# A change to a kernel

A Trainium2 kernel in Tile for eight cores. Each change is traced through the code before it is run; then its result is given, and at the end why.

## The inputs

From the reference program:

~~~python
kernel_name = 'mk_seq_postln_d1_jaxref_r8_bc5ac0'
_drawn_inputs = setup_float32
def setup_float32(seed: int=0):
    np.random.seed(seed)
    _w = jnp.asarray
    def _L0_attn_setup():
        import jax, jax.numpy as jnp
        import numpy as np
        B, S, E, H = (2, 256, 512, 32)
        D = E // H
        ROPE_BASE = 10000.0
        MASK_VAL = -66504.0
        def _rope(x, cos, sin):
            x1, x2 = jnp.split(x, 2, axis=-1)
            return jnp.concatenate([x1 * cos - x2 * sin, x2 * cos + x1 * sin], axis=-1)
        key = jax.random.key(0)
        k1, k2, k3, k4, k5 = jax.random.split(key, 5)
        return {'hidden_states': jax.random.normal(k1, (B, S, E), dtype=jnp.float32), 'qkv_w': jax.random.normal(k2, (E, 3 * E), dtype=jnp.float32) * 0.02, 'qkv_b': jax.random.normal(k3, (3 * E,), dtype=jnp.float32) * 0.02, 'out_w': jax.random.normal(k4, (E, E), dtype=jnp.float32) * 0.02, 'out_b': jax.random.normal(k5, (E,), dtype=jnp.float32) * 0.02}
    _L0_attn_in = _L0_attn_setup()
    def _L0_ffn_setup():
        import jax, jax.numpy as jnp
        import numpy as np
        NUM_EXPERTS = 8
        RANK = 32
        ALPHA = 16.0
        TOP_K = 2
        TEMPERATURE = 1.0
        GAMMA = 0.5
        SOFT_TOPK_TEMP = 0.5
        N_GRAM = 2
        EPS = 1e-06
        key = jax.random.key(0)
        ks = jax.random.split(key, 6)
        d_in, d_out = (512, 512)
        Bsz, T = (4, 256)
        x = jax.random.normal(ks[0], (Bsz, T, d_in), dtype=jnp.float32)
        W = jax.random.normal(ks[1], (d_out, d_in), dtype=jnp.float32) / np.sqrt(d_in)
        b = jax.random.normal(ks[2], (d_out,), dtype=jnp.float32) * 0.01
        A = jax.random.normal(ks[3], (d_in, RANK), dtype=jnp.float32) / np.sqrt(d_in)
        Bmat = jax.random.normal(ks[4], (RANK, d_out), dtype=jnp.float32) * 0.01
        LiMEs = jax.random.normal(ks[5], (NUM_EXPERTS, RANK), dtype=jnp.float32) * 0.1
        return {'x': x, 'W': W, 'b': b, 'A': A, 'Bmat': Bmat, 'LiMEs': LiMEs}
    _L0_ffn_in = _L0_ffn_setup()
    _d = {'L0_attn_hidden_states': _L0_attn_in['hidden_states'], 'L0_attn_qkv_w': _L0_attn_in['qkv_w'], 'L0_attn_qkv_b': _L0_attn_in['qkv_b'], 'L0_attn_out_w': _L0_attn_in['out_w'], 'L0_attn_out_b': _L0_attn_in['out_b'], 'L0_ffn_W': _L0_ffn_in['W'], 'L0_ffn_b': _L0_ffn_in['b'], 'L0_ffn_A': _L0_ffn_in['A'], 'L0_ffn_Bmat': _L0_ffn_in['Bmat'], 'L0_ffn_LiMEs': _L0_ffn_in['LiMEs']}
    _x0 = _d['L0_attn_hidden_states']
    _d['L0_attn_hidden_states'] = jax.random.normal(jax.random.fold_in(jax.random.key(0), 1), (2, 1024, 512), dtype=_x0.dtype)
    del _x0
    return _d
def setup_float32(seed=0):
    import zlib
    import numpy as np
    out = dict(_drawn_inputs(seed))
    spreads = {}
    factors = {'L0_attn_qkv_w': 3.565,
     'L0_attn_qkv_b': 6.16,
     'L0_attn_out_w': 3.141,
     'L0_attn_out_b': 2.971,
     'L0_ffn_b': 8.0,
     'L0_ffn_A': 8.0,
     'L0_ffn_Bmat': 8.0,
     'L0_ffn_LiMEs': 8.0}
    for name, (base, spread) in spreads.items():
        noise = np.random.default_rng([zlib.crc32(name.encode()), seed]).standard_normal(out[name].shape)
        drawn = base * np.exp(spread * noise) if base else spread * noise
        out[name] = jnp.asarray(drawn.astype(out[name].dtype))
    for name, factor in factors.items():
        out[name] = (out[name] * factor).astype(out[name].dtype)
    return out
def setup_inputs():
    return {k: jnp.asarray(v).astype(jnp.bfloat16) for k, v in setup_float32(0).items()}
~~~

## The kernel

This version passes the check below. Parts that the changes do not touch are left out, as marked.

~~~python
import numpy as np
import ml_dtypes
from concourse import mybir, bass
from concourse.libnrt import PhysicalAddress, logical_to_physical_core_id, get_dma_mask_from_physical
from concourse.bass import RemoteDMATransfer, Dst
AF = mybir.ActivationFunctionType
ALU = mybir.AluOpType
AX = mybir.AxisListType
ET = mybir.EngineType
BF = mybir.dt.bfloat16
F32 = mybir.dt.float32
S, E, D = 1024, 512, 16
R, NX = 32, 8
LIM = 1e16
NORM2 = 300.0
def input_shard_spec():
    return {"L0_attn_hidden_states": ("core_a", None, None)}
def np_bf16(a):
    return np.ascontiguousarray(a).astype(ml_dtypes.bfloat16)
def rope_tables():
    f = 1.0 / 10000.0 ** (np.arange(8, dtype=np.float32) / 8.0)
    ang = np.arange(S, dtype=np.float32)[None, :] * f[:, None]
    c, s = np.cos(ang), np.sin(ang)
    cos, sin = np.concatenate([c, c], axis=0), np.concatenate([-s, s], axis=0)
    return np.stack([np.tile(cos, (8, 1)), np.tile(sin, (8, 1))], axis=1)
def pair_matrices():
    i = np.arange(128)
    swap, head = i[:, None] == (i[None, :] ^ 8), i[:, None] // 16 == i[None, :] // 16
    return np.stack([swap.astype(np.float32), head / NORM2], axis=1)
def head_masks():
    i = np.arange(128)
    return np.stack([(i // 16 % 4 == m) for m in range(4)], axis=1).astype(np.float32)
# ... lines 33 to 40 left out
            us += [[(m, 0, kt, 0, 512)] for m in range(4)]
        us += [[(m, 0, b, 0, 512)] for m in range(4)]
        us += [[(m, 0, b + 1, 128, 384), (m, 384, b + 3, 384, 128)] for m in range(4)]
        us += [[(m, 0, b + 2, 256, 256), (m + 1, 256, b + 2, 256, 256)] for m in (0, 2)]
        us += [[(m, 0, b - 1, q0, 256), (m + 1, 256, b - 1, q0, 256)] for q0 in (0, 256) for m in (0, 2)]
    return us
class Kernel:
    def __init__(self, tc, ins, outs):
        self.tc, self.nc, self.ins, self.outs = tc, tc.nc, ins, outs
    def run(self):
        tc, nc, ins = self.tc, self.nc, self.ins
        x = ins["L0_attn_hidden_states"]
        wqkv, bqkv = ins["L0_attn_qkv_w"], ins["L0_attn_qkv_b"]
        wo, bo = ins["L0_attn_out_w"], ins["L0_attn_out_b"]
        W, bW = ins["L0_ffn_W"], ins["L0_ffn_b"]
        A, Bm, Li = ins["L0_ffn_A"], ins["L0_ffn_Bmat"], ins["L0_ffn_LiMEs"]
        V, G, P, T = nc.vector, nc.gpsimd, nc.scalar, nc.tensor
        with tc.sbuf_pool(name="const", bufs=1) as cp, \
                tc.sbuf_pool(name="work", bufs=2) as wp, \
                tc.psum_pool(name="ps_s", bufs=2) as ps_s, \
                tc.psum_pool(name="ps_acc", bufs=1) as ps_acc, \
                tc.psum_pool(name="ps_m", bufs=1) as ps_m:
            tiles = {}
            def sb(shape, dt, name):
                if name not in tiles:
                    tiles[name] = cp.tile(shape, dt, name=name)
                return tiles[name]
            flip = [0, True]
            def misc(dt=F32, tag=None):
                flip[0] ^= tag is None
                tag = tag or ("yb" if flip[0] and flip[1] else "misc")
                return ps_m.tile([128, 512 if dt == F32 else 1024], dt, name=tag, tag=tag)
            def warm(n=1, tag=None):
                ps = misc(F32, tag)
                for _ in range(n):
                    T.matmul(ps[:], lhsT=zeros[:, 0:128], rhs=zeros[:], start=True, stop=True)
            redo = [0]
            ctxr = [[sb([128, 4, 128], BF, f"ctxr{i}{p}") for p in range(2)] for i in range(2)]
            mxr = [sb([3, 8, 1], F32, f"mxr{i}") for i in range(2)]
            allout = [[sb([128, 8, n], BF, f"allout{i}{k}") for k, n in enumerate((512, 512))] for i in range(2)]
            xt = [sb([128, 4, 512], BF, f"xt{h}") for h in range(2)]
            pair_d = nc.inline_tensor(np_bf16(pair_matrices()), name="pair_d")
            rope_d = nc.inline_tensor(np_bf16(rope_tables()), name="rope_d")
            qm_d = nc.inline_tensor(head_masks(), name="qm_d")
            pair = sb([128, 2, 128], BF, "pair")
            rope = [sb([128, 2, 512], BF, f"rope{h}") for h in range(2)]
            qm = sb([128, 4], F32, "qm")
            wq = sb([128, 4, 3, 128], BF, "wq")
            brow = sb([128, 3, 128], BF, "brow")
            V.memset(brow[:], 0.0)
            xrt = x[0].rearrange("(h t p) e -> h p t e", h=2, p=128)
            for i in range(2):
                nc.sync.dma_start(out=xt[0][:, 2 * i:2 * i + 2], in_=xrt[0][:, 2 * i:2 * i + 2])
            g = nc.scalar.partition_id() % 4
            for k in (1, 0):
                nc.scalar.dma_start(out=wq[:, :, k, :], in_=wqkv[:, bass.ds(g * 128 + k * 512, 128)].rearrange("(c p) n -> p c n", p=128))
                if k:
                    nc.scalar.dma_start(out=brow[0:1], in_=bqkv.rearrange("(o k n) -> o k n", o=1, k=3)[:, :, bass.ds(g * 128, 128)])
            gs = nc.sync.partition_id() % 4
            nc.sync.dma_start(out=pair[:], in_=pair_d[:, :, :])
            nc.sync.dma_start(out=rope[0][:, :, 0:256], in_=rope_d[:, :, 0:256])
            nc.sync.dma_start(out=qm[:], in_=qm_d[:, :])
            nc.sync.dma_start(out=wq[:, :, 2, :], in_=wqkv[:, bass.ds(gs * 128 + 1024, 128)].rearrange("(c p) n -> p c n", p=128))
            nc.sync.dma_start(out=rope[0][:, :, 256:512], in_=rope_d[:, :, 256:512])
            nc.sync.dma_start(out=xt[1][:], in_=xrt[1])
            nc.sync.dma_start(out=rope[1][:], in_=rope_d[:, :, 512:1024])
            wo_s = sb([128, 4, 512], BF, "wo_s")
            nc.sync.dma_start(out=wo_s[:], in_=wo.rearrange("(c p) n -> p c n", p=128))
            w_s = sb([128, 4, 512], BF, "w_s")
            nc.sync.dma_start(out=w_s[:], in_=W.rearrange("(c p) n -> p c n", p=128))
            xres = sb([128, 2, 512], BF, "xres")
            for p in range(2):
                xp = x[0, bass.ds(gs * 128 + p * 512, 128), :].rearrange("(m two) e -> m two e", two=2)
                for two in range(2):
                    nc.sync.dma_start(out=xres[64 * two:64 * two + 64, p, :], in_=xp[:, two, :])
            a_s = sb([128, 4, R], BF, "a_s")
            nc.sync.dma_start(out=a_s[:], in_=A.rearrange("(c p) n -> p c n", p=128))
            bm_s = sb([R, 512], BF, "bm_s")
            nc.sync.dma_start(out=bm_s[:], in_=Bm[:, :])
            li_s = sb([NX, R], BF, "li_s")
            nc.sync.dma_start(out=li_s[:], in_=Li[:, :])
            rows = sb([128, 2, 512], BF, "rows")
            G.memset(rows[:], 0.0)
            nc.sync.dma_start(out=rows[0:1, 0, :], in_=bo.rearrange("(o n) -> o n", o=1))
            nc.sync.dma_start(out=rows[0:1, 1, :], in_=bW.rearrange("(o n) -> o n", o=1))
            zeros = sb([128, 512], BF, "zeros")
            V.memset(zeros[:], 0.0)
            ident = sb([128, 128], BF, "ident")
            G.memset(ident[:], 1.0)
            G.affine_select(out=ident[:], in_=ident[:], pattern=[[1, 128]], compare_op=ALU.is_equal, fill=0.0, base=0, channel_multiplier=-1)
            ones128 = sb([128, 256], BF, "ones128")
            ones = ones128[0:1, 0:128]
            V.memset(ones128[:], 1.0)
            onesf = sb([1, 128], F32, "onesf")
            V.memset(onesf[:], 1.0)
            vq = sb([128, 8, 8, 17], BF, "vq")
            G.memset(vq[:], 1.0)
            eps = sb([128, 1], F32, "eps")
            V.memset(eps[:], 1e-5)
            mhalf = sb([128, 1], F32, "mhalf")
            V.memset(mhalf[:], -0.5)
            inv = sb([128, 128], BF, "inv")
            V.memset(inv[:], 1.0 / 512)
            P.preload_act_table_set("natural_log_exp_and_others")
            wps = misc()
            for _ in range(5):
                T.matmul(wps[:], lhsT=zeros[:, 0:128], rhs=zeros[:], start=True, stop=True)
            xT = [[sb([128, 4, 256], BF, f"xT{h}{i}") for i in range(2)] for h in range(2)]
            QT = [sb([128, 512], BF, f"QT{h}") for h in range(2)]
            KM = [[sb([128, 512], BF, f"KM{m}{h}") for h in range(2)] for m in range(4)]
            def xpose0(t, bank, eng):
                ps = bank(BF)
                for c in range(4):
                    T.transpose(ps[:, c * 128:(c + 1) * 128], xt[0][:, t, c * 128:(c + 1) * 128], ident[:])
                eng(xT[0][t // 2][:, :, (t % 2) * 128:(t % 2 + 1) * 128], ps[:, 0:512].rearrange("p (c n) -> p c n", c=4))
            def xpose(h, t):
                ps = misc(BF)
                for c in range(4):
                    T.transpose(ps[:, c * 128:(c + 1) * 128], xt[h][:, t, c * 128:(c + 1) * 128], ident[:])
                V.tensor_copy(xT[h][t // 2][:, :, (t % 2) * 128:(t % 2 + 1) * 128], ps[:, 0:512].rearrange("p (c n) -> p c n", c=4))
            tg = sb([128, 8], F32, "tg")
            tgm = sb([128, 8], F32, "tgm")
            tgr = sb([128, 8], F32, "tgr")
            def proj(h, k, lo, n, ps, act=False, pool=False, sq_pool=False):
                d = {}
                cs = slice(lo, lo + n)
                j = 4 * h + lo // 128 + k
                t, r = tg[:, j:j + 1], tgr[:, j:j + 1]
                def tile(name, bufs=2):
                    name = name + str(n)
                    return wp.tile([128, n], BF, name=name, tag=name, bufs=bufs if n == 256 else 2)
                def mm(part=0, chunks=range(4)):
                    if "ps" not in d:
                        d["ps"] = ps()[:, 0:n]
                    out = d["ps"][:, 256 * part:256 * part + 256]
                    for c in chunks:
                        T.matmul(out, lhsT=wq[:, c, k, :], rhs=xT[h][lo // 256 + part][:, c, :], start=c == 0, stop=False)
                    if 3 in chunks:
                        T.matmul(out, lhsT=brow[:, k, :], rhs=ones128[:, 0:256], start=False, stop=True)
                def tb():
                    d["tb"] = tile("tb", 5)
                    (P.copy if act else V.tensor_copy)(d["tb"][:], d["ps"])
                    if redo[0] == 0:
                        d["sq"] = tile("sq", 4)
                        if act:
                            P.square(d["sq"][:], d["ps"])
                        else:
                            (G if sq_pool else V).tensor_tensor(out=d["sq"][:], in0=d["tb"][:], in1=d["tb"][:], op=ALU.mult)
                def rot(bank):
                    d["sw"] = bank()[:, 0:n]
                    T.matmul(d["sw"], lhsT=pair[:, 0, :], rhs=d["tb"][:], start=True, stop=True)
                    d["tc"] = tile("tc", 5)
                    (G if pool else V).tensor_tensor(out=d["tc"][:], in0=d["tb"][:], in1=rope[h][:, 0, cs], op=ALU.mult)
                def norm(bank):
                    d["n2"] = bank()[:, 0:n // 2]
                    for i in range(2):
                        T.matmul(d["n2"], lhsT=pair[:, 1, :], rhs=d["sq"][:, i * n // 2:(i + 1) * n // 2], start=i == 0, stop=i == 1)
                def red():
                    V.tensor_reduce(tgm[:, j:j + 1], d["n2"], axis=AX.X, op=ALU.max)
                def bound():
                    V.tensor_scalar(out=t, in0=tgm[:, j:j + 1], scalar1=1.0, scalar2=None, op0=ALU.max)
                def recip():
                    V.reciprocal(r, t)
                def sin():
                    d["ts"] = tile("ts", 3)
                    V.tensor_tensor(out=d["ts"][:], in0=d["sw"], in1=rope[h][:, 1, cs], op=ALU.mult)
                def add_():
                    V.tensor_tensor(out=d["tc"][:] if k or redo[0] == 0 else QT[h][:, cs], in0=d["tc"][:], in1=d["ts"][:], op=ALU.add)
                def cap():
                    V.tensor_scalar(out=QT[h][:, cs], in0=d["tc"][:], scalar1=r, scalar2=None, op0=ALU.mult)
                def caps():
                    d["qt"] = sb([128, 4], F32, f"qt{j}")
                    V.tensor_scalar(out=d["qt"][:], in0=qm[:], scalar1=r, scalar2=None, op0=ALU.mult)
                def mask(m, on_pool=False):
                    q = d.get("qt", qm)[:, m:m + 1]
                    if on_pool:
                        G.tensor_tensor(out=KM[m][h][:, cs], in0=d["tc"][:], in1=q.to_broadcast([128, n]), op=ALU.mult)
                    else:
                        V.tensor_scalar(out=KM[m][h][:, cs], in0=d["tc"][:], scalar1=q, scalar2=None, op0=ALU.mult)
                class F:
                    pass
                f = F()
                f.__dict__.update(mm=mm, tb=tb, rot=rot, norm=norm, red=red, bound=bound, recip=recip, sin=sin, add=add_, cap=cap, caps=caps, mask=mask, j=j)
                return f
            vps = {}
            def vmm(kt, tag=None):
                h, t = kt // 4, kt % 4
                if t % 2 == 0:
                    vps[h] = misc(F32, tag)
                for c in range(4):
                    T.matmul(vps[h][:, (t % 2) * 128:(t % 2 + 1) * 128], lhsT=xT[h][t // 2][:, c, (t % 2) * 128:(t % 2 + 1) * 128], rhs=wq[:, c, 2, :], start=c == 0, stop=False)
                T.matmul(vps[h][:, (t % 2) * 128:(t % 2 + 1) * 128], lhsT=ones128[:, 0:128], rhs=brow[:, 2, :], start=False, stop=True)
            def vadd(kt):
                h = kt // 4
                V.tensor_copy(vq[:, kt:kt + 2, :, 0:16], vps[h][:, 0:256].rearrange("p (t n d) -> p t n d", t=2, d=16))
            ctxs = [[sb([128, 2, 128], BF, f"ctxs{p}{i}") for i in range(2)] for p in range(2)]
            ctxT = [sb([128, 4, 2, 64], BF, f"ctxT{p}") for p in range(2)]
            units = [(p, segs) for p in range(2) for segs in units_of(p)]
            last, first = {}, {}
            for u, (p, segs) in enumerate(units):
                first.setdefault(p, u)
                for m, off, kt, q0, n in segs:
                    for qi in range(q0 // 128, (q0 + n) // 128):
                        last[p, qi // 2] = (u, off + qi * 128 - q0)
            accs = {}
            recs = sb([128, 4, 2, 8], F32, "recs")
            negmax = sb([1, 8, S], BF, "negmax")
            def row_maxima():
                cm = sb([128, 128], F32, "cm")
                G.memset(cm[:], 0.0)
                G.affine_select(out=cm[:], in_=cm[:], pattern=[[-1, 128]], compare_op=ALU.is_ge, fill=-3e38, base=0, channel_multiplier=1)
                for h in range(8):
                    rg = slice(64 * (h // 4), 64 * (h // 4) + 64)
                    for t in range(8):
                        st = ps_s.tile([128, 2, 512], F32, name="st", tag="st")
                        sf = st[:].rearrange("p a b -> p (a b)")
                        n = 128 * t + 128
                        for a in range((n + 511) // 512):
                            w = min(512, n - 512 * a)
                            T.matmul(sf[:, 512 * a:512 * a + w], lhsT=QT[t // 4][rg, (t % 4) * 128:(t % 4 + 1) * 128], rhs=KM[h % 4][a][rg, 0:w], start=True, stop=True)
                        sm = wp.tile([128, 1024], F32, name="smask", tag="smask", bufs=2)
                        V.tensor_copy(sm[:, 0:n], sf[:, 0:n])
                        V.tensor_tensor(out=sm[:, n - 128:n], in0=sm[:, n - 128:n], in1=cm[:], op=ALU.add)
                        mc = wp.tile([128, 1], F32, name="mc", tag="mc")
                        V.tensor_reduce(mc[:], sm[:, 0:n], axis=AX.X, op=ALU.max)
                        mb = wp.tile([128, 1], BF, name="mb", tag="mb")
                        V.tensor_scalar(out=mb[:], in0=mc[:], scalar1=-1.0, scalar2=None, op0=ALU.mult)
                        ps = misc(BF)
                        T.transpose(ps[0:1, 0:128], mb[:], ident[:])
                        V.tensor_copy(negmax[:, h, n - 128:n], ps[0:1, 0:128])
            def scores(u):
                p, segs = units[u]
                st = ps_s.tile([128, 2, 512], F32, name="st", tag="st")
# ... lines 274 to 279 left out
                pt = wp.tile([128, 2, 512], BF, name="pt", tag="pt", bufs=9)
# ... lines 281 to 291 left out
            def fill(p, i, start=False):
                T.matmul(accs[p, i][:].rearrange("p a b c -> p (a b c)"), lhsT=zeros[:, 0:128], rhs=zeros[:, 0:272], start=start, stop=False, skip_group_check=True)
            def values(u, pt):
                p, segs = units[u]
                if u == first[p]:
                    for i in range(2):
                        accs[p, i] = ps_acc.tile([128, 2, 8, 17], F32, name=f"acc{i}", tag=f"acc{i}")
# ... lines 299 to 308 left out
            def normalise(p, i):
                acc = accs[p, i]
                rec = recs[:, 2 * p + i]
                V.reciprocal(rec, acc[:, :, :, 16])
                for a in range(2):
                    V.tensor_tensor(out=ctxs[p][i][:, a].rearrange("p (n d) -> p n d", d=16), in0=acc[:, a, :, 0:16],
                                    in1=rec[:, a].unsqueeze(2).to_broadcast([128, 8, 16]), op=ALU.mult)
            def ctx_out(p, i):
                ps = misc(BF)
                for a in range(2):
                    T.transpose(ps[:, a * 128:(a + 1) * 128], ctxs[p][i][:, a], ident[:])
                V.tensor_copy(ctxT[p][:, 2 * i:2 * i + 2], ps[:, 0:256].rearrange("p (a m two) -> p a two m", a=2, two=2))
            WT = sb([128, 4, 512], BF, "WT")
# ... lines 322 to 325 left out
            def wcentre(o):
                junk = wp.tile([128, 512], BF, name="junk", tag="junk")
                mw = wp.tile([128, 1], F32, name="mw", tag="mw")
                V.tensor_scalar(out=junk[:], in0=w_s[:, o, :], scalar1=1.0 / 512, scalar2=None, op0=ALU.mult, op1=ALU.add, accum_out=mw[:])
                V.tensor_scalar(out=w_s[:, o, :], in0=w_s[:, o, :], scalar1=mw[:], scalar2=None, op0=ALU.subtract)
            def wtrans(c):
                ps = misc(BF)
                for o in range(4):
                    T.transpose(ps[:, o * 128:(o + 1) * 128], w_s[:, o, c * 128:(c + 1) * 128], ident[:])
                V.tensor_copy(WT[:, c, :], ps[:, 0:512])
            liT = sb([R, NX], BF, "liT")
            aT = sb([R, 512], BF, "aT")
            def small1():
                V.tensor_scalar(out=bm_s[:], in0=bm_s[:], scalar1=0.5, scalar2=None, op0=ALU.mult)
                V.tensor_copy(identf[:], ident[:])
                ps = misc()
                for c in range(4):
                    T.matmul(ps[:, 0:R], lhsT=inv[:], rhs=a_s[:, c, :], start=c == 0, stop=c == 3)
                V.tensor_tensor(out=ac[:], in0=a_s[:], in1=ps[:, 0:R].unsqueeze(1).to_broadcast([128, 4, R]), op=ALU.subtract)
            def small2():
                ps = misc(BF)
                T.transpose(ps[0:R, 512:512 + NX], li_s[:], ident[0:NX, 0:NX])
                for c in range(4):
                    T.transpose(ps[0:R, c * 128:(c + 1) * 128], ac[:, c, :], ident[:])
                V.tensor_copy(liT[:], ps[0:R, 512:512 + NX])
                V.tensor_copy(aT[:], ps[0:R, 0:512])
            def small3():
                ps = misc()
                for c in range(4):
                    T.matmul(ps[:, c * 8:(c + 1) * 8], lhsT=aT[:, c * 128:(c + 1) * 128], rhs=liT[:], start=True, stop=True)
                T.matmul(ps[:, 32:40], lhsT=ones128[:, 0:128], rhs=rows[:, 1, 0:8], start=True, stop=True)
                V.tensor_copy(w16[:, :, 8:16], ps[:, 0:32].rearrange("p (c n) -> p c n", c=4))
                V.tensor_copy(w16[:, :, 0:8], WT[:, :, 0:8])
                V.memset(b16[:], 0.0)
                V.tensor_copy(b16[:, 0:8], ps[:, 32:40])
# ... lines 361 to 366 left out
            def ffn(p):
                d = {}
                def alloc():
                    if p == 0:
                        flip[1] = False
                        d["y"] = ps_m.tile([128, 512], F32, name="y0", tag="yb")[:]
                    else:
                        d["y"] = ps_s.tile([128, 2, 512], F32, name="st", tag="st")[:, 0, :]
                    ybank[p] = d["y"]
                    T.matmul(d["y"], lhsT=ones128[:, 0:128], rhs=rows[:, 0, :], start=True, stop=False, skip_group_check=True)
                def alloc2():
                    d["yT"] = ps_s.tile([128, 2, 512], F32, name="st", tag="st")[:, 0, :]
                    d["hz"] = ps_acc.tile([128, 512], F32, name="hz", tag="acc0")[:]
                    T.matmul(d["yT"], lhsT=zeros[:, 0:128], rhs=zeros[:], start=True, stop=False, skip_group_check=True)
                def resid():
                    T.matmul(d["y"], lhsT=ident[:], rhs=xres[:, p, :], start=False, stop=False, skip_group_check=True)
                    for c in range(4 * p):
                        T.matmul(d["yT"][:, c * 128:(c + 1) * 128], lhsT=rows[:, 0, c * 128:(c + 1) * 128], rhs=ones128[:, 0:128], start=False, stop=False, skip_group_check=True)
                        T.matmul(d["yT"][:, c * 128:(c + 1) * 128], lhsT=xres[:, p, c * 128:(c + 1) * 128], rhs=ident[:], start=False, stop=False, skip_group_check=True)
                def ymm(s):
                    T.matmul(d["y"], lhsT=ctxr[redo[0]][p][:, s, :], rhs=wo_s[:, s, :], start=False, stop=s == 3, skip_group_check=True)
                def stats():
                    st = wp.tile([128, 6], F32, name="bn", tag="bn")
                    V.bn_stats(st[:], d["y"])
                    d["mv"] = wp.tile([128, 2], F32, name="mva", tag="mva")
                    V.bn_aggr(d["mv"][:], st[:])
                    d["ve"] = wp.tile([128, 1], F32, name="ve", tag="ve")
                    V.tensor_scalar(out=d["ve"][:], in0=d["mv"][:, 1:2], scalar1=1e-5, scalar2=None, op0=ALU.add)
                    V.tensor_scalar(out=epsb[p][:], in0=d["ve"][:], scalar1=1e-5, scalar2=None, op0=ALU.mult)
                def yTmm(c, two):
                    ts = slice(64 * two, 64 * two + 64)
                    for s in range(4):
                        T.matmul(d["yT"][:, c * 128 + 64 * two:c * 128 + 64 * two + 64], lhsT=wo_s[:, s, c * 128:(c + 1) * 128], rhs=ctxr[redo[0]][p][:, s, ts],
                                 start=False, stop=s == 3, skip_group_check=True)
                def rstd():
                    d["rstd"] = sb([128, 1], F32, f"rstd{p}")
                    if p == 0:
                        G.tensor_tensor(out=d["rstd"][:], in0=d["ve"][:], in1=mhalf[:], op=ALU.pow)
                        return
                    P.activation(d["rstd"][:], d["mv"][:, 1:2], AF.Ln, bias=eps[:])
                    P.activation(d["rstd"][:], d["rstd"][:], AF.Exp, scale=-0.5)
                def ybf():
                    d["yb"] = wp.tile([128, 512], BF, name="yb_", tag="yb_", bufs=1)
                    V.tensor_copy(d["yb"][:], d["y"])
                def ytr():
                    d["yT"] = misc(BF)
                    for c in range(4):
                        T.transpose(d["yT"][:, c * 128:(c + 1) * 128], d["yb"][:, c * 128:(c + 1) * 128], ident[:])
                    V.tensor_copy(yTs[p][:].rearrange("p c n -> p (c n)"), d["yT"][:, 0:512])
                def ycopy(two):
                    ts = slice(64 * two, 64 * two + 64)
                    P.copy(yTs[p][:, :, ts], d["yT"].rearrange("p (c n) -> p c n", c=4)[:, :, ts])
                def anchors():
                    if p == 0:
                        d["hz"] = misc()[:]
                    for c in range(4):
                        T.matmul(d["hz"][64 * p:64 * p + 64, 256:272], lhsT=yTs[p][:, c, 64:128], rhs=w16[:, c, :], start=c == 0, stop=c == 3)
                def heads():
                    pr = slice(64 * p, 64 * p + 64)
                    if p == 0:
                        rsa = sb([64, 1], F32, "rsa")
                        V.tensor_copy(rsa[:], d["rstd"][64:128, :])
                    else:
                        rsa = d["rstd"][64:128, :]
                    V.scalar_tensor_tensor(out=hd[pr, :], in0=d["hz"][pr, 256:272], scalar=rsa, in1=b16[pr, :], op0=ALU.mult, op1=ALU.add)
                def zmm():
                    for c in range(4):
                        T.matmul(d["hz"][0:R, 0:128], lhsT=ac[:, c, :], rhs=yTs[p][:, c, :], start=c == 0, stop=c == 3)
                    V.tensor_copy(zT[:, p * 128:(p + 1) * 128], d["hz"][0:R, 0:128])
                def hmm(c):
                    T.matmul(d["y"], lhsT=yTs[p][:, c, :], rhs=WT[:, c, :], start=False, stop=False, skip_group_check=True)
                def bias0():
                    d["stdb"] = wp.tile([128, 1], BF, name="stdb", tag="stdb")
                    V.tensor_tensor(out=d["stdb"][:], in0=d["ve"][:], in1=d["rstd"][:], op=ALU.mult)
                def bias():
                    ps = misc(BF)
                    T.transpose(ps[0:1, 0:128], d["stdb"][:], ident[:])
                    d["stdr"] = wp.tile([1, 128], BF, name="stdr", tag="stdr")
                    V.tensor_copy(d["stdr"][:], ps[0:1, 0:128])
                def bias2():
                    T.matmul(d["y"], lhsT=d["stdr"][:], rhs=rows[0:1, 1, :], start=False, stop=True, skip_group_check=True)
                class F:
                    pass
                f = F()
                f.__dict__.update(alloc=alloc, alloc2=alloc2, resid=resid, ymm=ymm, stats=stats, yTmm=yTmm, rstd=rstd, ybf=ybf, ytr=ytr, ycopy=ycopy, anchors=anchors, heads=heads, zmm=zmm, hmm=hmm, bias0=bias0, bias=bias, bias2=bias2)
                return f
            mx3 = sb([3, 1], F32, "mx3")
# ... lines 454 to 457 left out
            over = sb([128, 1], F32, "over")
            def norm_flag():
                V.tensor_reduce(over[:], tg[:], axis=AX.X, op=ALU.max)
                V.tensor_scalar(out=over[:], in0=over[:], scalar1=1.0, scalar2=None, op0=ALU.is_gt)
            def range_flag():
                lim = sb([128, 2], F32, "lim")
                rf = recs[:].rearrange("p a b c -> p (a b c)")
                V.tensor_reduce(lim[:, 0:1], rf, axis=AX.X, op=ALU.max)
                V.tensor_reduce(lim[:, 1:2], rf, axis=AX.X, op=ALU.min)
                V.tensor_scalar(out=am[:, 2:3], in0=lim[:, 0:1], scalar1=LIM, scalar2=None, op0=ALU.is_gt)
                V.tensor_scalar(out=lim[:, 1:2], in0=lim[:, 1:2], scalar1=1.0 / LIM, scalar2=None, op0=ALU.is_lt)
                V.tensor_tensor(out=am[:, 2:3], in0=am[:, 2:3], in1=lim[:, 1:2], op=ALU.max)
                V.tensor_tensor(out=am[:, 2:3], in0=am[:, 2:3], in1=over[:], op=ALU.max)
            def local_max():
                V.tensor_reduce(am[:, 0:2], hd[:].rearrange("p (s e) -> p s e", s=2), axis=AX.X, op=ALU.max, apply_absolute_value=True)
                ps = misc()
                T.transpose(ps[0:3, 0:128], am[:], identf[:])
                V.tensor_reduce(mx3[:], ps[0:3, 0:128], axis=AX.X, op=ALU.max)
# ... lines 476 to 482 left out
            def routing(f1):
# ... lines 484 to 487 left out
                for c in range(4):
                    f1.hmm(c)
                si = sb([128, 2], F32, "si")
                V.tensor_scalar(out=si[:], in0=sc[:, 0:2], scalar1=1e-6, scalar2=2.0, op0=ALU.max, op1=ALU.mult)
                V.reciprocal(si[:], si[:])
                V.tensor_scalar(out=lg[:, 8:16], in0=hd[:, 0:8], scalar1=si[:, 0:1], scalar2=None, op0=ALU.mult)
                V.scalar_tensor_tensor(out=lg[:, 8:16], in0=hd[:, 8:16], scalar=si[:, 1:2], in1=lg[:, 8:16], op0=ALU.mult, op1=ALU.add)
                nm = sb([128, 1], F32, "nm")
                V.max(out=lg[:, 0:8], in_=lg[:, 8:16])
                V.tensor_reduce(nm[:], lg[:, 8:16], axis=AX.X, op=ALU.max, negate=True)
                f1.bias()
                f1.bias2()
                s2 = sb([128, 1], F32, "s2")
                P.activation(e[:, 0:16], lg[:], AF.Exp, bias=nm[:], accum_out=s2[:])
                rs = sb([128, 1], F32, "rs")
                V.reciprocal(rs[:], s2[:])
                V.tensor_scalar(out=dd[:, 0:8], in0=e[:, 8:16], scalar1=e[:, 1:2], scalar2=rs[:], op0=ALU.subtract, op1=ALU.mult)
                P.activation(dd[:, 0:8], dd[:, 0:8], AF.Exp, scale=-4.0)
                V.tensor_scalar(out=e[:, 16:17], in0=s2[:], scalar1=0.5e-9, scalar2=None, op0=ALU.mult)
                V.tensor_scalar(out=dd[:, 0:8], in0=dd[:, 0:8], scalar1=1.0, scalar2=None, op0=ALU.add)
                V.reciprocal(dd[:, 0:8], dd[:, 0:8])
                wgt = sb([128, 9], F32, "wgt")
# ... lines 510 to 525 left out
            def ln2(zp):
                for p in range(2):
                    T.matmul(ybank[p], lhsT=zp[:, p].rearrange("p two m -> p (two m)"), rhs=bm_s[:], start=False, stop=True, skip_group_check=True)
                for p in range(2):
                    st = wp.tile([128, 6], F32, name="bn", tag="bn")
                    V.bn_stats(st[:], ybank[p])
                    mv = wp.tile([128, 2], F32, name="mvb", tag="mvb")
                    V.bn_aggr(mv[:], st[:])
                    r2 = sb([128, 1], F32, f"r2{p}")
                    P.activation(r2[:], mv[:, 1:2], AF.Ln, bias=epsb[p][:])
                    P.activation(r2[:], r2[:], AF.Exp, scale=-0.5)
                    for pp, lo, n, ot in outt:
# ... lines 538 to 540 left out
            with tc.collective(replica_groups=groups, shared_outs=[t[:] for k in range(2) for t in (*ctxr[k], mxr[k], *allout[k])], sems=10) as cc:
                sems = [cc.sems[5 * k:5 * k + 5] for k in range(2)]
                def exchange(p):
                    sa, rx = sems[redo[0]][p], ctxr[redo[0]][p]
                    for arm in tc.SwitchCoreId([ET.Pool], n=128):
                        base, me = arm.logical - arm.logical % 8, arm.logical % 8
                        tr = []
                        for r in range(4):
                            ph = logical_to_physical_core_id(base + me // 4 * 4 + r, 0, trn_type="TRN2")
                            pa = PhysicalAddress.from_phys(ph)
                            m = get_dma_mask_from_physical(arm.pa.phys, ph) & (0x1111 << r)
                            assert bin(m).count("1") == 4
                            tr.append(RemoteDMATransfer(dma_engine_mask=m, src=ctxT[p][:, r].rearrange("p two m -> p (two m)"), dst=Dst(rx[:, me % 4, :], rid=pa.rid, pnc=pa.pnc, write_sem=sa.sem)))
                        cc.remote_dma_fused(tr)
                    cc.wait_inc(sa, 16, acquire=[rx[:]])
                def finish(f1):
# ... lines 557 to 559 left out
                    if redo[0] == 0:
                        range_flag()
                    warm(4)
                    for s in range(4):
                        f1.ymm(s)
                    for c in range(4):
                        f1.yTmm(c, 1)
                    f1.stats()
                    f1.ycopy(1)
                    f1.rstd()
                    f1.anchors()
                    for c in range(4):
                        f1.yTmm(c, 0)
                    f1.heads()
                    f1.ycopy(0)
                    f1.bias0()
                    local_max()
                    cc.remote_dma_broadcast_einops(rx[:], mx3[:], remote_sem=sm, repeat="R p f -> S p R f")
                    f1.zmm()
                    cc.wait_inc(sm, 16, acquire=[rx[:]])
                    ln2(routing(f1))
# ... lines 581 to 600 left out
                                    b, two = q // 2, q % 2
                                    (nc.scalar if two else nc.sync).dma_start(out=o[two, :, b, :, p, lo:lo + n], in_=ao[k][64 * two:64 * two + 64, 4 * b:4 * b + 4, :])
                def second_pass():
                    redo[0], flip[1] = 1, True
                    accs.clear()
                    for h in range(2):
                        for lo in (0, 256):
                            for k in range(2):
                                f = proj(h, k, lo, 256, misc)
                                f.mm()
                                f.tb()
                                f.rot(misc)
                                f.sin()
                                f.add()
                                for m in range(4 * k):
                                    f.mask(m)
                    row_maxima()
                    for u in range(len(units)):
                        values(u, scores(u))
                        for p in range(2):
                            for i in range(2):
                                if last[p, i][0] == u:
                                    ctx_out(p, i)
                            if last[p, 1][0] == u:
                                exchange(p)
                                if p == 0:
                                    second_ffn0()
                    f1 = ffn(1)
                    f1.alloc()
                    finish(f1)
                def second_ffn0():
                    f = ffn(0)
                    f.alloc()
                    f.resid()
                    for s in range(4):
                        f.ymm(s)
                    f.stats()
                    f.ybf()
                    f.rstd()
                    f.ytr()
                    f.anchors()
                    f.heads()
                    f.zmm()
                    for c in range(4):
                        f.hmm(c)
                    f.bias0()
                    f.bias()
                    f.bias2()
                def acc_bank(i):
                    return lambda dt=F32: ps_acc.tile([128, 512 if dt == F32 else 1024], dt, name=f"pj{i}", tag=f"acc{i}")
                def ybank_(dt=F32):
                    return misc(dt, "yb")
                def st_bank():
                    return ps_s.tile([128, 2, 512], F32, name="st", tag="st")[:, 0, :]
                def tagged(tag):
                    return lambda dt=F32: misc(dt, tag)
                stA, stB = (ps_s.tile([128, 2, 512], F32, name="st", tag="st") for _ in range(2))
                K0 = proj(0, 1, 0, 256, lambda: stA[:, 0, :], act=True)
                Q0 = proj(0, 0, 0, 256, acc_bank(0), act=True, pool=True)
                Q1 = proj(0, 0, 256, 256, acc_bank(1), act=True, pool=True)
                K1 = proj(0, 1, 256, 256, lambda: stB[:, 0, :], act=True, pool=True)
                Q2 = proj(1, 0, 0, 512, tagged("misc"))
                K2 = proj(1, 1, 0, 512, tagged("misc"), sq_pool=True)
                xpose0(0, acc_bank(0), V.tensor_copy)
                xpose0(1, acc_bank(1), P.copy)
                xpose0(2, misc, V.tensor_copy)
                xpose0(3, misc, V.tensor_copy)
                V.memset(tg[:], 1.0)
                K0.mm()
                K0.tb()
                Q0.mm()
                Q0.tb()
                K0.rot(misc)
                K0.norm(lambda: stA[:, 1, 0:256])
                Q1.mm(0, (0, 1))
                Q0.rot(misc)
                Q0.norm(lambda: stA[:, 1, 128:256])
                Q1.mm(0, (2, 3))
                Q1.tb()
                K1.mm()
                K1.tb()
                K0.sin()
                K0.add()
                V.tensor_reduce(tgm[:, Q0.j:Q0.j + 1], stA[:, 1, 0:256], axis=AX.X, op=ALU.max)
                Q0.sin()
                Q0.bound()
                Q0.add()
                Q0.recip()
                K0.mask(0)
                Q0.cap()
                vmm(0)
                vmm(1)
                bank0, bank1 = acc_bank(0)(), acc_bank(1)()
                Q1.rot(lambda: bank0)
                Q1.norm(lambda: bank0[:, 256:512])
                K0.mask(1)
                K0.mask(2)
                K0.mask(3)
                f0 = ffn(0)
                def tail1():
                    Q1.sin()
                    Q1.red()
                    K1.sin()
                    Q1.bound()
                    K1.red()
                    Q1.recip()
                    Q1.add()
                    K1.bound()
                    Q1.cap()
                    K1.recip()
                    vadd(0)
                    K1.add()
                    K1.caps()
                bg = {
                    0: [lambda: K1.rot(lambda: bank1), lambda: K1.norm(lambda: bank1[:, 256:512]), tail1],
                    1: [lambda: K1.mask(0), lambda: warm(1, "yb")],
                    2: [lambda: K1.mask(1), lambda: warm(1, "yb"), lambda: K1.mask(2), lambda: K1.mask(3)], 3: [lambda: xpose(1, 0)], 4: [lambda: xpose(1, 1), lambda: xpose(1, 2)], 5: [lambda: xpose(1, 3)],
                    6: [Q2.mm, lambda: vmm(2, "yb")], 7: [lambda: Q2.mm(1), Q2.tb], 8: [lambda: vmm(3), lambda: vadd(2)], 9: [lambda: Q2.rot(tagged("misc")), Q2.sin],
                    10: [lambda: Q2.norm(tagged("yb")), Q2.add, Q2.red, Q2.bound, Q2.recip, Q2.cap],
                    11: [warm, lambda: wcentre(0)],
                    12: [lambda: ctx_out(0, 0), lambda: wcentre(1)], 13: [K2.mm, lambda: wcentre(2)], 14: [lambda: K2.mm(1), K2.tb], 15: [lambda: K2.rot(tagged("yb")), K2.sin],
                    16: [lambda: K2.norm(tagged("misc")), K2.add, K2.red, K2.bound, K2.recip, K2.caps], 17: [lambda: ctx_out(0, 1), lambda: exchange(0), lambda: wcentre(3)],
                    18: [lambda: wtrans(0)], 19: [lambda: wtrans(1)], 20: [lambda: wtrans(2)], 21: [small1, lambda: wtrans(3)], 22: [f0.alloc, f0.resid],
                    23: [lambda: f0.ymm(0), lambda: vmm(4)], 24: [lambda: f0.ymm(1), lambda: vmm(5), lambda: vadd(4)], 25: [lambda: f0.ymm(2), lambda: vmm(6)],
                    26: [lambda: f0.ymm(3), lambda: vmm(7), lambda: vadd(6), f0.stats, f0.rstd, f0.ybf], 27: [small2], 28: [f0.bias0], 29: [f0.ytr], 30: [small3], 31: [f0.anchors],
                    32: [f0.zmm, f0.heads], 33: [lambda: f0.hmm(0)], 34: [lambda: f0.hmm(1), f0.bias], 35: [lambda: f0.hmm(2)], 36: [lambda: f0.hmm(3), norm_flag],
                }
                for m in range(4):
                    bg[17 + m].append(lambda m=m: K2.mask(m, True))
                fills = {}
                pts = []
                done = 0
                for u in range(len(units)):
                    pts.append(scores(u))
                    for fn in bg.get(u, ()):
                        fn()
                    lag = 3 if done < 12 else 4 if u < 34 else max(1, 37 - u)
                    p = units[done][0]
                    if (p, 1) in accs:
                        for k in range(fills.get(u, 0)):
                            fill(p, 1)
                    while done <= u - lag:
                        values(done, pts[done])
                        done += 1
                f1 = ffn(1)
                while done < len(units):
                    if done == len(units) - 1:
                        ctx_out(1, 0)
                        f0.bias2()
                        f1.alloc()
                    values(done, pts[done])
                    done += 1
                warm(2)
                ctx_out(1, 1)
                exchange(1)
                finish(f1)
                again = nc.values_load(flagi[0:1, 0:1], min_val=0, max_val=1)
                with tc.If(again, preferred_fallthrough_block=False):
                    second_pass()
def kernel(tc, ins, outs):
    with tc.manual_schedule():
        Kernel(tc, ins, outs).run()
~~~

## The check

Each version is built for the chip and then run in the instruction-level simulator with its race detector on. The run must end, and the outputs must be finite and agree with the reference within bounds. A version can fail by a data race, a semaphore race, a deadlock, NaN or inf, wrong values, a read of memory that it has not written, or a refusal by the build. The simulator fills memory that was never written with NaN and refuses most reads of bytes that still belong to an earlier tile. Tile gives a tile its slot at its first write; tiles of one tag take their slots in the order in which the code first writes them, while other ready work may be reordered; a deadlock over slots is found when the kernel is built. The race detector takes semaphore waits and drains, with what follows from them, as order. Queue order serves between TensorE's matmuls and transposes, except in the row-tile case below; on another engine it does not order a compute instruction's write after an earlier compute instruction's read, whatever the distance. It also counts as data races, when nothing orders them, two engines on one PSUM bank and 32-partition quadrant, reads included; two matmuls from different row tiles of one tiling mode into one bank and quadrant; and two Pool instructions in which different Q7 cores both read or both write the same 16 partitions, the cores being counted from each operand's start partition. A wait on an engine's compute instruction covers its earlier compute instructions. Most reads of SBUF or PSUM bytes last written under another tensor's name are refused, padding included.

## Change 1, to the kernel above

~~~diff
--- before.py
+++ after.py
@@ -153,8 +153,8 @@
                 for c in range(4):
                     T.transpose(ps[:, c * 128:(c + 1) * 128], xt[0][:, t, c * 128:(c + 1) * 128], ident[:])
                 eng(xT[0][t // 2][:, :, (t % 2) * 128:(t % 2 + 1) * 128], ps[:, 0:512].rearrange("p (c n) -> p c n", c=4))
-            def xpose(h, t):
-                ps = misc(BF)
+            def xpose(h, t, tag):
+                ps = misc(BF, tag)
                 for c in range(4):
                     T.transpose(ps[:, c * 128:(c + 1) * 128], xt[h][:, t, c * 128:(c + 1) * 128], ident[:])
                 V.tensor_copy(xT[h][t // 2][:, :, (t % 2) * 128:(t % 2 + 1) * 128], ps[:, 0:512].rearrange("p (c n) -> p c n", c=4))
@@ -713,20 +713,19 @@
                     K1.caps()
                 bg = {
                     0: [lambda: K1.rot(lambda: bank1), lambda: K1.norm(lambda: bank1[:, 256:512]), tail1],
-                    1: [lambda: K1.mask(0), lambda: warm(1, "yb")],
-                    2: [lambda: K1.mask(1), lambda: warm(1, "yb"), lambda: K1.mask(2), lambda: K1.mask(3)], 3: [lambda: xpose(1, 0)], 4: [lambda: xpose(1, 1), lambda: xpose(1, 2)], 5: [lambda: xpose(1, 3)],
-                    6: [Q2.mm, lambda: vmm(2, "yb")], 7: [lambda: Q2.mm(1), Q2.tb], 8: [lambda: vmm(3), lambda: vadd(2)], 9: [lambda: Q2.rot(tagged("misc")), Q2.sin],
-                    10: [lambda: Q2.norm(tagged("yb")), Q2.add, Q2.red, Q2.bound, Q2.recip, Q2.cap],
-                    11: [warm, lambda: wcentre(0)],
-                    12: [lambda: ctx_out(0, 0), lambda: wcentre(1)], 13: [K2.mm, lambda: wcentre(2)], 14: [lambda: K2.mm(1), K2.tb], 15: [lambda: K2.rot(tagged("yb")), K2.sin],
-                    16: [lambda: K2.norm(tagged("misc")), K2.add, K2.red, K2.bound, K2.recip, K2.caps], 17: [lambda: ctx_out(0, 1), lambda: exchange(0), lambda: wcentre(3)],
+                    1: [lambda: vmm(2, "yb")], 2: [lambda: vmm(3), lambda: vadd(2)], 3: [lambda: xpose(1, 0, "misc")], 4: [lambda: xpose(1, 1, "yb"), lambda: K1.mask(0)],
+                    5: [lambda: xpose(1, 2, "misc"), lambda: K1.mask(1)], 6: [Q2.mm, lambda: xpose(1, 3, "yb"), lambda: K1.mask(2)],
+                    7: [lambda: Q2.mm(1), Q2.tb, lambda: K1.mask(3)], 9: [lambda: Q2.rot(tagged("misc")), lambda: Q2.norm(tagged("yb")), Q2.sin, Q2.red, Q2.add, Q2.bound, Q2.recip, Q2.cap],
+                    11: [lambda: warm(1, "misc"), lambda: wcentre(0)],
+                    12: [lambda: ctx_out(0, 0), lambda: wcentre(1)], 13: [K2.mm, lambda: wcentre(2)], 14: [lambda: K2.mm(1), K2.tb], 15: [lambda: vmm(4, "yb")],
+                    16: [lambda: vmm(5), lambda: vadd(4), lambda: K2.rot(tagged("misc")), K2.sin], 17: [lambda: ctx_out(0, 1), lambda: exchange(0), lambda: K2.norm(tagged("yb")), K2.red, K2.add, K2.bound, K2.recip, K2.caps, lambda: wcentre(3)],
                     18: [lambda: wtrans(0)], 19: [lambda: wtrans(1)], 20: [lambda: wtrans(2)], 21: [small1, lambda: wtrans(3)], 22: [f0.alloc, f0.resid],
-                    23: [lambda: f0.ymm(0), lambda: vmm(4)], 24: [lambda: f0.ymm(1), lambda: vmm(5), lambda: vadd(4)], 25: [lambda: f0.ymm(2), lambda: vmm(6)],
-                    26: [lambda: f0.ymm(3), lambda: vmm(7), lambda: vadd(6), f0.stats, f0.rstd, f0.ybf], 27: [small2], 28: [f0.bias0], 29: [f0.ytr], 30: [small3], 31: [f0.anchors],
-                    32: [f0.zmm, f0.heads], 33: [lambda: f0.hmm(0)], 34: [lambda: f0.hmm(1), f0.bias], 35: [lambda: f0.hmm(2)], 36: [lambda: f0.hmm(3), norm_flag],
+                    23: [lambda: f0.ymm(0)], 24: [lambda: f0.ymm(1)], 25: [lambda: f0.ymm(2)],
+                    26: [lambda: f0.ymm(3), f0.stats, f0.rstd, f0.ybf], 27: [small2], 28: [lambda: vmm(6), lambda: vmm(7), lambda: vadd(6), f0.bias0], 29: [f0.ytr], 30: [small3, lambda: f0.hmm(0)], 31: [f0.anchors, lambda: f0.hmm(1)],
+                    32: [f0.zmm, f0.heads], 33: [lambda: f0.hmm(2)], 35: [f0.bias], 36: [lambda: f0.hmm(3), norm_flag],
                 }
                 for m in range(4):
-                    bg[17 + m].append(lambda m=m: K2.mask(m, True))
+                    bg[18 + m].append(lambda m=m: K2.mask(m, True))
                 fills = {}
                 pts = []
                 done = 0
~~~

### Trace

1. The diff, in order.
   - `xpose` takes a tag and passes it to `misc(BF, tag)`, so its four calls no longer toggle `flip[0]`.
   - bg 1–2: the warms go. `vmm(2,"yb")`, `vmm(3)` and `vadd(2)` move up from 6–8. `K1.mask(0..3)` moves from 1–2 to 4, 5, 6, 7.
   - bg 3–6: the xposes of half 1 take tags misc, yb, misc, yb.
   - bg 9–11: Q2's rot, norm and chain merge into 9, and the warm at 11 is tagged misc.
   - bg 15–17: `vmm(4,"yb")`, `vmm(5)` and `vadd(4)` arrive from 23–24. K2.rot goes to 16 on misc and K2.norm to 17 on yb, after the exchange.
   - bg 23–36: `vmm(6)`, `vmm(7)` and `vadd(6)` go to 28. hmm(0), hmm(1) and hmm(2) go to 30, 31 and 33, and `f0.bias` to 35.
   - `K2.mask(m)` moves from 17+m to 18+m.

2. Names and keys. `bg[18 + m]` needs keys 18 to 21, and all four remain. Keys 8, 10 and 34 vanish, and `bg.get(u, ())` covers them. Each printed call of `xpose` gives three arguments.

3. Does the changed parity put an untagged tile on a bank still in use? Toggles before the loop: `wps`, two xpose0 calls with `misc`, K0.rot, Q0.rot, `vmm(0)`; six, so `vmm(0)` is on misc (state 0). In the loop the next untagged tiles are ctx_out(0,0) as 7th (yb), ctx_out(0,1) as 8th (misc), wtrans(0) as 9th (yb), wtrans(1) misc, wtrans(2) yb, small1 misc, wtrans(3) yb. Then `f0.alloc` sets `flip[1] = False`, so every later untagged tile is misc. The two tags have one slot each.

4. The yb slot in sequence: Q0.rot (read by Q0.sin), vmm(2) at 1 (read by vadd(2) at 2), xpose(1,1) at 4, xpose(1,3) at 6, Q2.norm at 9 (read by Q2.red), ctx_out(0,0) at 12, vmm(4) at 15 with vmm(5) and vadd(4) at 16, K2.norm at 17 (read by K2.red), wtrans(0), wtrans(2), wtrans(3), then y0 at 22. Each is read out before the next first write in code order. After 22 no printed tile asks for yb in the first pass, so y0 stays whole until `ln2`.

5. The misc slot: vmm(0) and vmm(1) end with vadd(0) in tail1 at 0. xpose(1,0) at 3 and xpose(1,2) at 5 are copied at once. Q2.mm opens misc at 6 and holds it to Q2.tb at 7; between them only xpose(1,3) allocates, on yb. Q2.rot at 9 is read by Q2.sin; then the warm at 11, K2.mm at 13 to K2.tb at 14, K2.rot at 16 to K2.sin, and ctx_out(0,1) at 17. Later: small2 at 27, vmm(6) to vadd(6) within 28, ytr at 29, small3 at 30, anchors at 31 held through heads at 32, bias at 35. hmm(1) inside that hold allocates nothing. No tile waits for a slot whose release stands behind it in the code, which closes the deadlock question for both tags.

6. Does `vps` get overwritten early? `vps[0]` is replaced by vmm(2) at 1, after vadd(0) at 0 has read it. `vps[1]` is set at 15, read at 16, then set again at 28. vmm(5)'s `start=True` clears the bank's written bits, as the Trainium skill's PSUM page says, but not data; vmm(4)'s group is already finished, so its columns stay.

7. Operands of the earlier work. vmm(2) and vmm(3) read `xT[0][1]`, filled before the loop. Q2.mm part 0 at 6 reads `xT[1][0]` from xposes at 3 and 4; part 1 at 7 reads `xT[1][1]` from 5 and 6. vmm(4) and vmm(5) read `xT[1][0]`.

8. Are KM columns 256:512 of half 0 read by `scores` before the later K1 masks write them? The p = 0 branch of `units_of` is among the left-out lines. What is printed bounds it: before the change vadd(2) stood at 8 while `values` with lag 3 had already issued units 0–4 by the end of trip 7. Those units therefore hold no key tile 2 or 3, or the old code would have multiplied the memset ones. mask(0) after scores(4) is thus in time. bg 36 must run and `done < 12` marks p = 0's end, which fits 12 units in groups of four heads m, with key tiles 2 and 3 at 8–11; masks finish at 7. The groups themselves are not shown, so a small doubt remains.

9. The K2 masks. mask(m) now issues on Pool at 18–21. In p = 1 the printed order puts key tiles before `b` first; with p = 1 starting at 12 and twelve such units, key tile 4 begins at 24. The `caps` tile `qt5` is written by VectorE at 17, before mask(0) at 18. `tc512` and `sq512` have two slots and only Q2 and K2 use them in this pass, so staying live across the exchange costs nothing. The Pool operands are SBUF and unchanged in shape.

10. Does moving K2's chain behind `exchange(0)` form a cycle across cores? The exchange sends `ctxT[0]`, whose copies are issued before it. Nothing a peer sends waits for K2.norm or caps.

11. V for half 1. vadd(4) at 16 precedes every unit with key tile 4. vadd(6) at 28: the first units with key tile 7 lie around 28, and with lag 4 their `values` issue at 32.

12. hmm(0) at 30 writes `d["y"]` after stats and ybf (both 26), and reads `yTs[0]` from 29 and `WT` finished at 21. Its readers of y have program-order dependencies that Tile waits on. hmm(1) at 31 adds likewise; hmm(3) at 36 and bias2 after the loop complete the sum. `f0.bias` at 35 reads stdb from 28, with two slots.

13. Second pass: it sets `flip[1] = True` and allocates mm and rot alternately, each read before the slot returns; the starting parity only swaps the banks. The removed warms only wrote PSUM that nobody read.

14. Weighing: no printed line yields a failure. The riskiest new access is scores reading KM half 0 after the delayed K1 masks, closed by the old position of vadd(2) for units 0–4 and by the four-head grouping for the rest. The forecast is a pass.

Verdict before the run: it passes the check (chance of passing: 88 in 100).

### Result

The version passed the check.

## Why change 1 passed

A near version deadlocked:

~~~text
concourse.bass_interp.DeadlockException: Deadlock detected!
Tile misc_487 (needed by I-488, InstMatmult from kernel.py::159) is waiting for a slot of tag 'misc' (without tag= or offset=, a tile's tag is its name) of pool 'ps_m' (bufs=1); all of that tag's slots are held by misc_481.
If the tiles on a line above must be live at the same time, raise bufs= for their tag or give some of them another tag.
Core 0, ins I-489, InstMatmult from kernel.py::159 deadlocked waiting for instruction I-488, InstMatmult from kernel.py::159 to start in instruction I-489
[cut]
~~~

From that version to this one:

~~~diff
--- before.py
+++ after.py
@@ -154,6 +154,6 @@
                     T.transpose(ps[:, c * 128:(c + 1) * 128], xt[0][:, t, c * 128:(c + 1) * 128], ident[:])
                 eng(xT[0][t // 2][:, :, (t % 2) * 128:(t % 2 + 1) * 128], ps[:, 0:512].rearrange("p (c n) -> p c n", c=4))
-            def xpose(h, t):
-                ps = misc(BF)
+            def xpose(h, t, tag):
+                ps = misc(BF, tag)
                 for c in range(4):
                     T.transpose(ps[:, c * 128:(c + 1) * 128], xt[h][:, t, c * 128:(c + 1) * 128], ident[:])
@@ -714,6 +714,6 @@
                 bg = {
                     0: [lambda: K1.rot(lambda: bank1), lambda: K1.norm(lambda: bank1[:, 256:512]), tail1],
-                    1: [lambda: vmm(2, "yb")], 2: [lambda: vmm(3), lambda: vadd(2)], 3: [lambda: xpose(1, 0)], 4: [lambda: xpose(1, 1), lambda: K1.mask(0)],
-                    5: [lambda: xpose(1, 2), lambda: K1.mask(1)], 6: [Q2.mm, lambda: xpose(1, 3), lambda: K1.mask(2)],
+                    1: [lambda: vmm(2, "yb")], 2: [lambda: vmm(3), lambda: vadd(2)], 3: [lambda: xpose(1, 0, "misc")], 4: [lambda: xpose(1, 1, "yb"), lambda: K1.mask(0)],
+                    5: [lambda: xpose(1, 2, "misc"), lambda: K1.mask(1)], 6: [Q2.mm, lambda: xpose(1, 3, "yb"), lambda: K1.mask(2)],
                     7: [lambda: Q2.mm(1), Q2.tb, lambda: K1.mask(3)], 9: [lambda: Q2.rot(tagged("misc")), lambda: Q2.norm(tagged("yb")), Q2.sin, Q2.red, Q2.add, Q2.bound, Q2.recip, Q2.cap],
                     11: [lambda: warm(1, "misc"), lambda: wcentre(0)],
~~~

The easiest place to break is trip 6. `Q2.mm` opens Q2's accumulator there under `tagged("misc")`, a tag with one slot in `ps_m` (`bufs=1`). Its last reader is `Q2.tb` in trip 7, after `Q2.mm(1)`, which reads `xT[1][1]`, half of it written by `xpose(1, 3)`. So `xpose(1, 3)`, which stands between them, must not need `misc`. The line `lambda: xpose(1, 3, "yb")` keeps it off; `yb`'s previous tile, from `xpose(1, 1, "yb")`, is copied out at trip 4.

In the near version the calls had no tag. Six untagged calls before the loop leave `flip[0]` at 0, so the four xposes get yb, misc, yb, misc. `xpose(1, 3)` therefore asks for `misc` while Q2 holds it, and Q2 can release it only after reading what `xpose(1, 3)` produces. The message shows this: `misc_487` waits for the slot held by `misc_481`, at the transposes of `xpose` (`kernel.py::159`). By the code `misc_481` is Q2's accumulator, the tag's tile just before it; the message does not name it.

The deciding rule, that a tile waits until its tag's slot is released, comes from the message and the code. The build stops there, so nothing reaches a chip.

The trace in hindsight. The forecast was right. Step 5 decided it, with step 4 for the other tag: it puts `Q2.mm` on misc from 6 to `Q2.tb` at 7 and notes that only `xpose(1,3)` allocates between, on yb. Step 7 supplies the other half, that part 1 of Q2 reads the `xT[1][1]` filled at 5 and 6. Two sentences claim too much, without harm to the forecast. Step 10's "Nothing a peer sends waits for K2.norm or caps" holds only for `exchange(0)`: `exchange(1)` sends `ctxT[1]`, which is computed from keys that `K2.caps` and `K2.mask` scale. Step 9 puts the key tiles before `b` first, but the printed `b - 1` units come last.

Steps 8, 9 and 11 rested on the left-out part of `units_of`: "fits 12 units", key tile 4 beginning at 24, key tile 7 around 28. The pass settles step 8's small doubt about the delayed K1 masks for the test's inputs; the grouping itself stays unprinted.

To carry over. When work is moved between the opening and the last read of a tile whose tag has one slot, list every allocation in that span with the tag it really gets, counting a toggling default by hand, and check whether the holder needs that work's result or, under `manual_schedule`, whether anything that the holder's release needs is written behind that work on the same engine.
